# A change to a kernel

A Trainium2 kernel in raw Bass. Each change is traced through the code before it is run; then its result is given, and at the end why.

## The inputs

From the reference program:

~~~python
kernel_name = 'mk_vit_tower_d1_tok_img1024_r4_4554fd'
~~~

The reference program's inputs, by name, type and shape:

~~~text
x: float32 [16, 5, 128, 128]
L0_tok_W: float32 [320, 256]
L0_tok_gamma: float32 [256]
L0_attn_Wq: float32 [256, 1024]
L0_attn_Wk: float32 [256, 1024]
L0_attn_Wv: float32 [256, 1024]
L0_attn_Wg: float32 [256, 1024]
L0_attn_Wa: float32 [256, 16]
L0_attn_ba: float32 [16]
L0_attn_Wo: float32 [1024, 256]
L0_attn_gn_w: float32 [1024]
L0_attn_gn_b: float32 [1024]
L0_ffn_w_router: float32 [256, 8]
L0_ffn_w1: float32 [8, 256, 1024]
L0_ffn_b1: float32 [8, 1024]
L0_ffn_w2: float32 [8, 1024, 256]
L0_ffn_b2: float32 [8, 256]
~~~

## The kernel

This version passes the check below. Parts that the changes do not touch are left out, as marked.

~~~python
from collections import namedtuple
from contextlib import ExitStack
import numpy as np
import concourse.bass as bass
from concourse import mybir
F32 = mybir.dt.float32
F32R = mybir.dt.float32r
I32 = mybir.dt.int32
U32 = mybir.dt.uint32
ALU = mybir.AluOpType
ACT = mybir.ActivationFunctionType
AX = mybir.AxisListType
P = 128
B = 16
S = 256
NS = S // P
C, PATCH, SIDE = 5, 8, 128
FEAT = C * PATCH * PATCH
KT = FEAT // P
KREM = FEAT - KT * P
E = 256
EC = E // P
H, D = 16, 64
DI = H * D
NP = DI // P
X = 8
HID = 1024
HC = HID // P
TOPK = 2
T = B * S
NPR = B // 2
TP = 2 * NS
GC = NP // 2
RING = 4
EPS = 1e-5
BLK = 256
# ... lines 37 to 42 left out
HB = 4
# ... lines 44 to 52 left out
NUM, WT, EX = E, E + 1, E + 3
EW = E + 5
LW = S + P
SP2 = 2 * S
def vit_layer(nc, xT, w_tok, gamma, wq, wk, wv, wg, wa, ba, wo, gn_w, gn_b,
# ... lines 58 to 60 left out
    with ExitStack() as ctx:
        def sb(name, shape, dt=F32):
            return ctx.enter_context(nc.sbuf_tensor(name, shape, dt))
        def sem(name):
            return ctx.enter_context(nc.semaphore(name))
        h_d = nc.dram_tensor("h_scratch", (B, P, NS * E), F32).ap()
# ... lines 67 to 75 left out
        gammaB = sb("gammaB", [P, E])
# ... lines 77 to 81 left out
        gnwh = sb("gnwh", [P, NP])
        gnbh = sb("gnbh", [P, NP])
        with nc.sbuf_tensor("big_w", [P, 20480], F32) as big_w:
            pass
        big_r = sb("big_r", [P, 20480], F32R)
        wsp = [[big_r[:, (2 * i + j) * 2048:(2 * i + j + 1) * 2048].rearrange("p (k n) -> p k n", k=EC)
                for j in range(2)] for i in range(4)]
        wo_sp = [big_r[:, 16384 + j * 2048:16384 + (j + 1) * 2048].rearrange("p (k n) -> p k n", k=NP)
                 for j in range(2)]
# ... lines 91 to 108 stand in the diff
        w1_f = [big_f[:, i * 2048:(i + 1) * 2048] for i in range(2)]
        w2_f = [big_f[:, 4096 + i * 2048:4096 + (i + 1) * 2048] for i in range(2)]
        mid_f = sb("mid_f", [P, max(4096, 2 * BS * (EW + E) + NGEL * BLK)])
        v_sb = mid_f[:, 0:4096].rearrange("p (t n) -> p t n", t=TP)
        rows_f = [mid_f[:, i * BS * EW:(i + 1) * BS * EW].rearrange("p (s n) -> p s n", s=BS) for i in range(2)]
        gel = [mid_f[:, 2 * BS * EW + i * BLK:2 * BS * EW + (i + 1) * BLK] for i in range(NGEL)]
        yo = [mid_f[:, 2 * BS * EW + NGEL * BLK + i * BS * E:2 * BS * EW + NGEL * BLK + (i + 1) * BS * E].rearrange("p (s n) -> p s n", s=BS) for i in range(2)]
        q_s = [sb(f"q_s{i}", [P, SP2]) for i in range(2)]
        k_s = [sb(f"k_s{i}", [P, SP2]) for i in range(2)]
        tq = sb("tq", [P, SP2])
        dec_x = sb("dec_x", [P, RING * 2 * LW])
        rows_u = [x[:, :, :].rearrange("p k n -> p (k n)")[:, 0:BS * EW].rearrange("p (s n) -> p s n", s=BS) for x in (xt, wt)]
        spare = xt[:, :, :].rearrange("p k n -> p (k n)")
        dec = [dec_x[:, i * 2 * LW:(i + 1) * 2 * LW].rearrange("p (h n) -> p h n", h=2) for i in range(RING)]
        att = [sb(f"att{i}", [P, LW]) for i in range(2)]
        h1 = sb("h1", [P, NS, E])
        turned = sb("turned", [P, NS * E])
# ... lines 126 to 128 left out
        h2 = sb("h2", [P, TP, E])
# ... lines 130 to 145 left out
        gm = sb("gm", [P, GC, 2])
        gd = sb("gd", [P, GC, 2])
        gt = sb("gt", [P, GC, 2])
        gr = sb("gr", [P, GC, 2])
        gsc = sb("gsc", [P, GC, 2])
        gbi = sb("gbi", [P, GC, 2])
# ... lines 152 to 185 left out
        b2_sb = [room(256, E), tq[:, E:2 * E]]
# ... lines 187 to 218 left out
        tro = table(1616, NU)
        sel = table(1628, NU)
        padf = table(1640, X)
        padi = sb("padi", [P, X], I32)
        ecol = [table(1712 + i, 1) for i in range(2)]
        wpart = [table(1720 + BS * i, BS) for i in range(2 * TOPK)]
        wsel = [table(1736 + BS * i, BS) for i in range(2)]
        tok = [sb(f"tok{i}", [P, BS], U32) for i in range(2)]
# ... lines 227 to 233 stand in the diff
        v_ps v_done q_ps k_ps g_ps tq_done tk_done tg_done sq_done sk_done s_ps mult_done o_ps o_done gst_done
        gn1_ps gn_step gt2_done gn2_ps gv_done gr_done yn_done gate_done yh_done yl_done
        wo_ps hb_in h2a_done h2_done h2_out b_st b_ve b_rs b_xn x2_ps x2_done lg_ps lg_done top_done topi_done ntop_done
        tope_done trec_done wall_done idxf_done pick_done both_done rk_ps rank_done taken_done rsel_done
        slot_done tail_done scat0 scat1 scat2 scat3 late_out tb1_in tb_in wf_in0 wf_in1 wf_in2 wf_in3 w1_inx tb1
        tb pad_out
        row_in0 row_in1 w1_in0 w1_in1 w2_in0 w2_in1 b_in0 b_in1 xe_ps xe_hi xe_lo w1_hi w1_lo w2_hi w2_lo
        hid_ps gel_done gh_done gl_done y_half y_ps y_done ecol_done wk_done wsel_done y_w added
        """.split()
        M = {n: sem(n) for n in names}
        block = ctx.enter_context(nc.Block())
        def three(part_w, part_x):
            return [(part_w[0], part_x[0]), (part_w[0], part_x[1]), (part_w[1], part_x[0])]
        def f32(ap):
            return ap.bitcast(F32)
        def plain(eng):
            eng.sem_inc(M["passed"])
        def have(eng, name, n):
            if n > 0:
                eng.wait_ge(M[name], n)
        def pair(n):
            return 0 <= n < NPR
# ... lines 256 to 261 left out
                    Blk(2 * q + 1, 1, q, 2 * q + 1 - NF, 4 * q + 2, 4 * q, q - 1, q - 1))
        def four(r):
            n, b, p, w = LAST // 2 + 2 * r, NL + 2 * r, 2 * LAST + 6 * r, NL // 2 + 1
            j = LAST + 4 * r
            before = p - 2 if isinstance(r, int) and r == 0 else p - 1
            return (Blk(j, 0, n, b, p, before, w + r, w + 2 * r),
                    Blk(j + 1, 1, n, None, p + 2, p, w + 2 * r, w + 2 * r),
                    Blk(j + 2, 0, n + 1, b + 1, p + 3, p + 2, r + 1, w + 1 + 2 * r),
                    Blk(j + 3, 1, n + 1, None, p + 5, p + 3, w + 1 + 2 * r, w + 1 + 2 * r))
# ... lines 271 to 276 stand in the diff
        @block.sync
        def _(sp):
            sp.dma_start(wt[:, 0:KT, :], w_tok[0:KT * P, :].rearrange("(k p) n -> p k n", p=P)).then_inc(M["wt_in"], 16)
            sp.dma_start(wt[0:KREM, KT, :], w_tok[KT * P:FEAT, :]).then_inc(M["wt_in"], 16)
            def load_patches(n):
                have(sp, "tok_ps", n)
                image = xT[:, n * S:(n + 1) * S]
                sp.dma_start(xt[:, 0:KT, :], image[0:KT * P, :].rearrange("(k p) n -> p k n", p=P)).then_inc(M["xt_in"], 16)
                sp.dma_start(xt[0:KREM, KT, :], image[KT * P:FEAT, :]).then_inc(M["xt_in"], 16)
            def store_h(n):
                sp.wait_ge(M["s1_h"], NS * (n + 1))
# ... lines 288 to 318 left out
            def load_b2(e, par):
                sp.dma_start(b2_sb[par], b2[bass.ds(e, 1), :].broadcast_to([P, E])).then_inc(M[f"b_in{par}"], 16)
# ... lines 321 to 330 left out
            def first_constants():
                sp.wait_ge(M["tok_ps"], B)
# ... lines 333 to 347 left out
            for dst, src in ((gammaB[:, :], gamma.rearrange("(a n) -> a n", a=1).broadcast_to([P, E])),
# ... lines 349 to 369 left out
            def ahead(p, c, u):
                if c + 2 < NP:
                    load_decay(p, c + 2, u)
                elif pair(p + 1):
                    load_decay(p + 1, c + 2 - NP, u)
            for p in range(NPR):
                for c in range(NP):
                    if pair(p + 1):
# ... lines 378 to 384 left out
                    if c == 0 and pair(p + 1):
                        load_patches(2 * p + 3)
                    if c == 3 and pair(p + 2):
                        load_patches(2 * p + 4)
                    if c in (5, 6) and pair(p - 1):
# ... lines 390 to 408 left out
                have(sp, "wsel_done", j - 1)
                load_early_rows(r, j % 2)
                have(sp, "gel_done", HC * (j - 1))
                if j == 1:
                    sp.wait_ge(M["sk_done"], NP * NPR)
                load_b1(e, j % 2)
                have(sp, "y_done", YB * (j - 1))
                load_b2(e, j % 2)
# ... lines 417 to 423 stand in the diff
                if not (isinstance(k.b, int) and k.b < 2):
                    sp.wait_ge(M["w2_lo"], WQ * (k.b - 1))
                load_w2(e, w2_f[k.par], f"w2_in{k.par}")
            def rows_whole(k):
                e, r = expert(k.j), place(k.j)
                if isinstance(k.b, int) and k.b < 2:
                    sp.wait_ge(M["o_ps"], 2 * NP * NPR)
                sp.wait_ge(M["xe_ps"], EC * (k.j - 1))
                sp.wait_ge(M["wsel_done"], k.j - 1)
                load_rows(r, k.par)
                sp.wait_ge(M["gel_done"], HC * (k.j - 1))
                load_b1(e, k.par)
# ... lines 436 to 439 left out
            def load_whole(k, before):
                weights_whole(k)
                bias2(before)
                rows_whole(k)
# ... lines 444 to 451 left out
            def load_one(k):
                e, r = expert(k.j), place(k.j)
                sp.wait_ge(M["wsel_done"], k.j - 1)
                load_unit(r, 1)
                sp.wait_ge(M["w1_lo"], WQ * NL)
                sp.wait_ge(M["hid_ps"], HC * (k.j - 1))
                load_w1(e, w1_f[1], "w1_in1")
                sp.wait_ge(M["gel_done"], HC * (k.j - 1))
                load_b1(e, 1)
                sp.wait_ge(M["w2_lo"], WQ * NL)
                sp.wait_ge(M["y_ps"], k.j - 1)
# ... lines 463 to 471 stand in the diff
            def pad_list(e):
                at = sp.value_load(padi[0:1, e:e + 1], min_val=e * CAP, max_val=e * CAP + T)
                sp.dma_start(lists_d[bass.ds(at, BLK), :], pad_d).then_inc(M["pad_out"], 16)
            for j in range(1, NF):
                load_next_early(j)
                if j == 1:
                    sp.wait_ge(M["mult_done"], 2 * H * NPR)
                    sp.dma_start(then, then_d.broadcast_to(then.shape)).then_inc(M["tb_in"], 16)
# ... lines 480 to 483 left out
            rows_whole(whole(NF))
# ... lines 485 to 520 left out
        def _(pool):
# ... lines 522 to 536 left out
            def embed_rsqrt(n):
                v = rs1[:, :, :].rearrange("p j s -> p (j s)")
                pool.wait_ge(M["s1_ve"], n + 1)
                pool.tensor_tensor(v, v, mhalf[:, 0:2 * NS], ALU.pow).then_inc(M["s1_rs"], 1)
            def group_rsqrt(g):
                v = gr[:, :, :].rearrange("p c u -> p (c u)")
                pool.wait_ge(M["gv_done"], g + 1)
                pool.tensor_tensor(v, v, mhalf[:, 0:2 * GC], ALU.pow).then_inc(M["gr_done"], 1)
# ... lines 545 to 554 left out
            for p in SPAN:
                main, nxt, post, routed = pair(p), pair(p + 1), pair(p - 1), pair(p - 2)
                for c in range(NP):
                    q, d = (p, c + 1) if c + 1 < NP else (p + 1, 0)
                    if pair(q):
# ... lines 560 to 605 left out
            def two_rounds(r):
                for i, k in enumerate(four(r)):
# ... lines 608 to 611 left out
            add_rows(four(ROUNDS)[0], BS)
            add_rows(four(ROUNDS)[1], 1)
        @block.scalar
        def _(act):
            def keep_xnT(n):
                u = n % 2
                act.wait_ge(M["s1_tps"], n + 1)
                if u == 0:
# ... lines 620 to 625 stand in the diff
                act.activation(za[:, :], zb[:, :], ACT.Abs).then_inc(M["sp_abs"], 1)
                act.wait_ge(M["sp_abs"], p + 1)
                act.activation(za[:, :], za[:, :], ACT.Exp, scale=-1.0).then_inc(M["sp_e"], 1)
                act.wait_ge(M["sp_e"], p + 1)
                act.activation(za[:, :], za[:, :], ACT.Ln, bias=1.0).then_inc(M["sp_l"], 1)
            def xn_hi(p):
                act.wait_ge(M["s1_xnT"], 2 * (p + 1))
                have(act, "g_ps", NP * p)
                act.activation(xn_sp[0][:, :, :].rearrange("p k n -> p (k n)"), xs[:, :, :].rearrange("p k n -> p (k n)"), ACT.Copy).then_inc(M["xh_done"], 1)
            def scaled_h(n):
                act.wait_ge(M["s1_rs"], n + 1)
                act.wait_ge(M["s1_xn"], NS * (n + 1))
                for s in range(NS):
                    act.activation(h1[:, s, :], h1[:, s, :], ACT.Copy, scale=rs1[:, 0, s:s + 1]).then_inc(M["s1_h"], 1)
            def keep_cum(p):
                act.wait_ge(M["ct_ps"], p + 1)
                have(act, "cum_out", 96 * p)
                act.activation(cumT[:, :], bank[6][0:TP * H, 0:P], ACT.Copy).then_inc(M["ct_copied"], 1)
            def weight_hi(i):
                act.wait_ge(M[f"ws_in{i % 3}"], 16 * (i // 3 + 1))
                act.activation(w_parts[i][0].rearrange("p k n -> p (k n)"), stage_w[i % 3], ACT.Copy).then_inc(M["ws_hi"], 1)
# ... lines 647 to 654 left out
            def tanh_g(p, c):
                act.wait_ge(M["g_ps"], NP * p + c + 1)
                if p == 0 and c == GC:
# ... lines 658 to 660 left out
            def keep_v(p, i, source):
                t, n = i % TP, i // TP
                act.wait_ge(M["v_ps"], 2 * TP * p + i + 1)
                have(act, "o_ps", 2 * NP * (p - 1) + (2 * GC if n == 0 else 2 * NP))
                act.activation(v_sb[:, t, n * 512:(n + 1) * 512], bank[source][:, :], ACT.Copy).then_inc(M["v_done"], 1)
            def decay(p, c, u):
                n = 2 * NP * p + 2 * c + u
                act.wait_ge(M["causal"], 2 * (n + 1))
                act.wait_ge(M["ncum_done"], p + 1)
                for hh in range(2):
                    for s, cols in ((0, slice(0, S)), (1, slice(S, LW))):
                        d = dec[n % RING][:, hh, cols]
# ... lines 673 to 679 stand in the diff
                for i in range(2 * j, 2 * j + 2):
                    for u in range(2):
                        o = osb[:, GC * g + i, u * S:(u + 1) * S]
                        act.activation(o, o, ACT.Identity, scale=gsc[:, i, u:u + 1], bias=gbi[:, i, u:u + 1]).then_inc(M["yn_done"], 1)
# ... lines 684 to 690 stand in the diff
                act.wait_ge(M["s1_tps"], min(2 * (n // 2 + 3), B))
                source = 6 if n % 2 == 0 and n < B - 2 else 7
                act.activation(xn2T[:, :, :].rearrange("p k n -> p (k n)"), bank[source][:, :], ACT.Copy).then_inc(M["x2_done"], 1)
            def top_exp(n):
                p, u = n // 2, n % 2
                act.wait_ge(M["ntop_done"], n + 1)
                have(act, "wall_done", p)
                for t in range(NS * u, NS * u + NS):
                    act.activation(tope[:, t, :], top[:, t, :], ACT.Exp, bias=ntop[:, t, :],
                                   accum_out=tsum[:, t, :]).then_inc(M["tope_done"], 1)
            def x_early(j):
# ... lines 702 to 705 left out
                for k in range(EC):
                    act.wait_ge(M["xe_ps"], EC * j + k + 1)
                    act.activation(xe_u[j % 2][:, k, :], bank[k][:, 0:BLK], ACT.Copy).then_inc(M["xe_lo"], 1)
            def x_one(k):
                act.wait_ge(M["hid_ps"], HC * (k.j - 1))
                for i in range(EC):
                    act.wait_ge(M["xe_ps"], EC * k.j + i + 1)
                    act.activation(xe_u[1][:, i, 0:P], bank[i][:, 0:P], ACT.Copy).then_inc(M["xe_lo"], 1)
            def x_hi(k, b_par):
                for i in range(EC):
                    act.wait_ge(M["xe_ps"], EC * k.j + i + 1)
                    act.wait_ge(M["hid_ps"], HC * (k.j - 1))
                    act.activation(xe_sp[b_par][0][:, i, :], bank[i][:, 0:BLK], ACT.Copy).then_inc(M["xe_hi"], 1)
            def w_hi(name, parts, staged, m, n, used, count, q):
# ... lines 720 to 723 left out
                act.activation(parts[0].rearrange("p k n -> p (k n)")[:, cols], staged[:, cols], ACT.Copy).then_inc(M[f"{name}_hi"], 1)
# ... lines 725 to 741 left out
            def hidden_hi(k, c):
                act.wait_ge(M["gel_done"], HC * k.j + c + 1)
                act.wait_ge(M["y_half" if c < HC // 2 else "y_ps"], k.j)
                act.activation(g_sp[0][:, c, :], gel[c % NGEL], ACT.Copy).then_inc(M["gh_done"], 1)
            def last_step(p):
                main, nxt = pair(p), pair(p + 1)
# ... lines 748 to 768 left out
            def step(p, c):
                main, nxt, post, routed = pair(p), pair(p + 1), pair(p - 1), pair(p - 2)
# ... lines 771 to 791 left out
                    affined(p, 0, 0)
                if main:
                    tanh_k(p, c + 1)
                if c == 6 and post:
                    keep_x2(2 * p - 1)
                if main:
                    decay(p, c + 1, 1)
                    if c in (1, 2):
                        keep_v(p, c + 4, 0)
# ... lines 801 to 806 stand in the diff
                if c == 2 and post:
                    y_hi(p - 1, 1, 0)
                if c == 3 and nxt:
                    scaled_h(2 * p + 3)
                if c == 6 and nxt:
                    keep_cum(p + 1)
                if c == 6 and main:
                    affined(p, 0, 1)
                if main:
                    tanh_g(p, c + 1)
            def start(c):
                if c == 0:
                    weight_hi(0)
                if c == 2:
                    weight_hi(1)
                if c == 3:
# ... lines 823 to 828 stand in the diff
                start(c)
                step(-1, c)
            for p in range(NPR):
                for c in range(NP):
                    step(p, c)
            for c in range(1, 5):
                active_early(0, c)
            active_early(0, 5)
            affined(NPR - 1, 1, 0)
# ... lines 838 to 864 left out
            act.wait_ge(M["wo_ps"], 4 * NPR)
            x_hi(first, 0)
            for q in range(WQ):
                w_hi("w2", w2_sp[0], w2_f[0], "w2_in0", 1, "y_ps", 2, q)
            def whole_row(k, b_par, nxt):
                activated(k, 0)
                for c in range(HC):
# ... lines 872 to 876 left out
                    if c >= HC - WQ:
                        w_hi("w2", w2_sp[1 - b_par], w2_f[nxt.par], f"w2_in{nxt.par}", nxt.w2n, "y_ps", k.j, c - (HC - WQ))
# ... lines 879 to 890 left out
            def one_row(k, b_par, after):
                for c in range(HC):
# ... lines 893 to 895 left out
                    if after is not None and c >= HC - WQ:
                        w_hi("w2", w2_sp[b_par], w2_f[0], "w2_in0", after.w2n, "y_ps", k.j - 1, c - (HC - WQ))
# ... lines 898 to 917 left out
            one_row(u0, 1, None)
        @block.tensor
        def _(pe):
            pe.wait_ge(M["wt_in"], 32)
            pe.wait_ge(M["zeroed"], 2)
            def tokens(n):
                pe.wait_ge(M["xt_in"], 32 * (n + 1))
                if n % 2 == 0:
# ... lines 926 to 935 stand in the diff
                pe.wait_ge(M["s1_xn"], NS * (n + 1))
                for k in range(EC):
                    for s in range(NS):
                        mm = pe.transpose(bank[6][:, k * S + s * P:k * S + (s + 1) * P], xn1[:, s, k * P:(k + 1) * P], ident[:, :])
                mm.then_inc(M["s1_tps"], 1)
            def logits(p):
                pe.wait_ge(M["s1_xnT"], 2 * (p + 1))
                for t in range(TP):
                    for k in range(EC):
                        mm = pe.matmul(bank[6][:, t * H:(t + 1) * H], xs[:, k, t * P:(t + 1) * P], wa_sb[:, k, :],
                                       start=(k == 0), stop=(k == EC - 1))
                mm.then_inc(M["s1_aps"], 1)
            def cum(p):
                have(pe, "x2_done", 2 * p - 3)
                pe.wait_ge(M["sp_la"], p + 1)
                pe.matmul(bank[6][:, 0:TP * H], upper[:, :], la[:, :, :].rearrange("p t n -> p (t n)"), start=True, stop=False,
                          skip_group_check=True)
                pe.matmul(bank[6][:, 0:TP * H].rearrange("p (u s n) -> p u s n", u=2, s=NS)[:, :, 1, :], ones[:, :],
                          la[:, 0:TP:NS, :], start=False, stop=True, skip_group_check=True).then_inc(M["cum_ps"], 1)
# ... lines 955 to 958 left out
            def values(p, i, target, free, count):
# ... lines 960 to 962 left out
                for k in range(EC):
                    for j, (wp, xp) in enumerate(three(wsp[2], xn_sp)):
                        mm = pe.matmul(bank[target][:, :], xp[:, k, t * P:(t + 1) * P], wp[:, k, n * 512:(n + 1) * 512],
                                       start=(k == 0 and j == 0), stop=(k == EC - 1 and j == 2))
                mm.then_inc(M["v_ps"], 1)
            def project(target, w, c, m):
                for k in range(EC):
                    for j, (wp, xp) in enumerate(three(wsp[w], xn_sp)):
                        mm = pe.matmul(bank[target][:, :], wp[:, k, c * P:(c + 1) * P], xp[:, k, :],
                                       start=(k == 0 and j == 0), stop=(k == EC - 1 and j == 2))
                mm.then_inc(M[m], 1)
# ... lines 974 to 992 left out
            def scores(p, c, u):
# ... lines 994 to 997 left out
                q, k = (x[c % 2][:, u * S:(u + 1) * S] for x in (q_s, k_s))
                for hh in range(2):
                    r = slice(D * hh, D * hh + D)
                    pe.matmul(bank[4 + hh][:, 0:S], k[r, 0:P], q[r, :], start=True, stop=True)
                for hh in range(2):
                    r = slice(D * hh, D * hh + D)
                    pe.matmul(bank[4 + hh][:, S:LW], k[r, P:S], q[r, P:S], start=True, stop=True).then_inc(M["s_ps"], 1)
            def weighted(p, c, u):
# ... lines 1006 to 1009 left out
                pe.wait_ge(M["v_done"], 2 * TP * p + (0 if c < GC else TP) + NS * (u + 1))
                for hh in range(2):
                    h = 2 * c + hh
                    pe.wait_ge(M["mult_done"], n + hh + 1)
                    pe.matmul(bank[3][D * hh:D * hh + D, u * S:(u + 1) * S], v_sb[:, NS * u, h * D:(h + 1) * D], att[hh][:, 0:S],
                              start=True, stop=False)
                for hh in range(2):
                    h = 2 * c + hh
                    mm = pe.matmul(bank[3][D * hh:D * hh + D, u * S + P:(u + 1) * S], v_sb[:, NS * u + 1, h * D:(h + 1) * D], att[hh][:, S:LW],
                                   start=False, stop=True)
                mm.then_inc(M["o_ps"], 1)
            def gn_mean(p, g, free, count):
                n = 2 * p + g
                have(pe, free, count)
                pe.wait_ge(M["gst_done"], GC * (n + 1))
                pe.matmul(bank[7][:, 0:2 * GC], half[:, :], gst[:, GC * g:GC * g + GC, :, 1], start=True, stop=True).then_inc(M["gn1_ps"], 1)
            def gn_var(p, g):
                n = 2 * p + g
                pe.wait_ge(M["gt2_done"], n + 1)
                pe.matmul(bank[7][:, 0:2 * GC], half[:, :], gt[:, :, :].rearrange("p c u -> p (c u)"), start=True, stop=True).then_inc(M["gn2_ps"], 1)
            def out_proj(p, g, u, target, free, count):
                if p == 0 and g == 0 and u == 0:
                    pe.wait_ge(M["ws_lo"], 5)
                have(pe, free, count)
# ... lines 1034 to 1040 stand in the diff
                mm.then_inc(M["wo_ps"], 1)
            def turn2(n, free, count, target=7):
                u = n % 2
                have(pe, free, count)
                pe.wait_ge(M["b_xn"], NS * (n + 1))
                for k in range(EC):
                    for s in range(NS):
                        mm = pe.transpose(bank[target][:, k * S + s * P:k * S + (s + 1) * P], xn2[:, NS * u + s, k * P:(k + 1) * P], ident[:, :])
                mm.then_inc(M["x2_ps"], 1)
            def route(n):
                pe.wait_ge(M["x2_done"], n + 1)
                have(pe, "gv_done", n + 3 if n % 2 == 0 and n < B - 2 else 0)
                for s in range(NS):
                    for k in range(EC):
                        mm = pe.matmul(bank[7][:, s * X:(s + 1) * X], xn2T[:, k, s * P:(s + 1) * P], wr_sb[:, k, :],
                                       start=(k == 0), stop=(k == EC - 1))
                mm.then_inc(M["lg_ps"], 1)
            def ranks(p, free, count):
# ... lines 1059 to 1061 left out
                pe.matmul(bank[7][:, 0:TP * X], strict[:, :], seen, start=True, stop=False, skip_group_check=True)
                for t in range(1, TP + 1):
                    mm = pe.matmul(bank[7][:, t * X:(TP + 1) * X], ones[:, :], seen[:, 0:(TP + 1 - t) * X], start=False, stop=(t == TP),
                                   skip_group_check=True)
                mm.then_inc(M["rk_ps"], 1)
            def turn_rows(k, rows, pieces):
                pe.wait_ge(M[f"row_in{k.par}"], 16 * (k.n + 1))
                have(pe, "xe_lo", EC * k.j) if isinstance(k.j, int) else pe.wait_ge(M["xe_lo"], EC * k.j)
                for i in range(EC):
                    for s in range(pieces):
                        mm = pe.transpose(bank[i][:, s * P:(s + 1) * P], rows[:, s, i * P:(i + 1) * P], ident[:, :])
                    mm.then_inc(M["xe_ps"], 1)
# ... lines 1074 to 1082 left out
            def early1(j, c):
# ... lines 1084 to 1095 left out
                for i in range(EC):
                    mm = pe.matmul(bank[hbank[c % HB]][:, 0:BLK], w[:, i, c * P:(c + 1) * P], xe_u[j % 2][:, i, :],
                                   start=(i == 0), stop=(i == EC - 1))
                mm.then_inc(M["hid_ps"], 1)
            def early2(j, c):
# ... lines 1101 to 1106 left out
                for s in range(BS):
                    mm = pe.matmul(bank[6][:, s * E:(s + 1) * E], gel_u[c][:, s * P:(s + 1) * P], w[:, c, :],
                                   start=(c == 0 and s == 0), stop=(c == HC - 1), skip_group_check=True)
                if c == HC // 2 - 1:
                    mm.then_inc(M["y_half"], 1)
                if c == HC - 1:
                    mm.then_inc(M["y_ps"], 1)
            def last_step(p):
                main, nxt = pair(p), pair(p + 1)
# ... lines 1116 to 1125 left out
                if pair(p + 2):
# ... lines 1127 to 1144 left out
            def step(p, c):
                main, nxt, post, routed = pair(p), pair(p + 1), pair(p - 1), pair(p - 2)
# ... lines 1147 to 1270 left out
            def layer1(k, b_par, chunks):
# ... lines 1272 to 1274 left out
                for c in chunks:
                    hidden_free(k, c)
                    for i in range(EC):
                        for j, (wp, xp) in enumerate(three(w1_sp[b_par], xe_sp[b_par])):
                            mm = pe.matmul(bank[hbank[c % HB]][:, 0:BLK], wp[:, i, c * P:(c + 1) * P], xp[:, i, :],
                                           start=(i == 0 and j == 0), stop=(i == EC - 1 and j == 2))
                    mm.then_inc(M["hid_ps"], 1)
            def layer2(k, b_par, chunks):
# ... lines 1283 to 1285 left out
                for c in chunks:
                    pe.wait_ge(M["gl_done"], HC * k.b + c + 1)
                    for s in range(BS):
                        for j, (wp, gp) in enumerate(three(w2_sp[b_par], g_sp)):
                            mm = pe.matmul(bank[6][:, s * E:(s + 1) * E], gp[:, c, s * P:(s + 1) * P], wp[:, c, :],
                                           start=(c == 0 and s == 0 and j == 0), stop=(c == HC - 1 and j == 2),
                                           skip_group_check=True)
                mm.then_inc(M["y_half" if c < HC - 1 else "y_ps"], 1)
            def one1(k, chunks):
# ... lines 1295 to 1298 left out
                for c in chunks:
                    hidden_free(k, c)
                    for i in range(EC):
                        mm = pe.matmul(bank[hbank[c % HB]][:, 0:P], w[:, i, c * P:(c + 1) * P], xe_u[1][:, i, 0:P],
                                       start=(i == 0), stop=(i == EC - 1))
                    mm.then_inc(M["hid_ps"], 1)
            def one2(k, chunks):
# ... lines 1306 to 1309 left out
                for c in chunks:
                    pe.wait_ge(M["gel_done"], HC * k.j + c + 1)
                    mm = pe.matmul(bank[6][:, 0:E], gel_1[c], w[:, c, :], start=(c == 0), stop=(c == HC - 1))
                mm.then_inc(M["y_half" if c < HC - 1 else "y_ps"], 1)
# ... lines 1314 to 1361 left out
        def _(dve):
            def embed(n):
                dve.wait_ge(M["tok_ps"], n + 1)
                have(dve, "h_out", 16 * n)
                rows = bank[6][:, :].rearrange("p (s n) -> p s n", s=NS)
                dve.bn_stats(st1[:, :, :].rearrange("p s k -> p (s k)"), rows.rearrange("p s n -> p n s")).then_inc(M["s1_st"], 1)
                dve.wait_ge(M["s1_st"], n + 1)
                for s in range(NS):
                    dve.scalar_tensor_tensor(out=h1[:, s, :], in0=rows[:, s, :], scalar=st1[:, s, 1:2], in1=gammaB[:, :],
                                             op0=ALU.subtract, op1=ALU.mult).then_inc(M["s1_u"], 1)
                have(dve, "s1_h", NS * n)
                dve.tensor_scalar(rs1[:, 0, :], st1[:, :, 2], 1.0 / E, EPS, ALU.mult, ALU.add).then_inc(M["s1_v0"], 1)
                dve.wait_ge(M["s1_v0"], n + 1)
                dve.tensor_scalar(eps0[:, :], rs1[:, 0, :], EPS, None, ALU.mult).then_inc(M["s1_v1"], 1)
                dve.wait_ge(M["s1_u"], NS * (n + 1))
                dve.bn_stats(st1u[:, :, :].rearrange("p s k -> p (s k)"), h1[:, :, :].rearrange("p s n -> p n s")).then_inc(M["s1_st2"], 1)
                dve.wait_ge(M["s1_st2"], n + 1)
                dve.wait_ge(M["s1_v1"], n + 1)
                dve.scalar_tensor_tensor(out=rs1[:, 1, :], in0=st1u[:, :, 2], scalar=1.0 / E, in1=eps0[:, :],
                                         op0=ALU.mult, op1=ALU.add).then_inc(M["s1_ve"], 1)
            def embed_norm(n):
                dve.wait_ge(M["s1_rs"], n + 1)
                have(dve, "s1_tps", n)
                have(dve, "lg_ps", 2 * (n // 2 - 2))
# ... lines 1386 to 1391 stand in the diff
                dve.tensor_tensor(zb[:, :].rearrange("p (t n) -> p t n", t=TP), bank[6][:, 0:TP * H].rearrange("p (t n) -> p t n", t=TP),
                                  baB[:, :].rearrange("p (a n) -> p a n", a=1).broadcast_to([P, TP, H]), ALU.add).then_inc(M["s1_z"], 1)
                dve.wait_ge(M["s1_z"], p + 1)
                dve.tensor_scalar(zm[:, :], zb[:, :], 0.0, None, ALU.max).then_inc(M["sp_m"], 1)
            def log_decay(p):
                dve.wait_ge(M["sp_l"], p + 1)
                dve.wait_ge(M["sp_m"], p + 1)
                have(dve, "cum_ps", p)
                dve.scalar_tensor_tensor(out=la[:, :, :].rearrange("p t n -> p (t n)"), in0=zm[:, :], scalar=-1.0,
                                         in1=za[:, :], op0=ALU.mult, op1=ALU.subtract).then_inc(M["sp_la"], 1)
# ... lines 1402 to 1408 left out
            def xn_lo(p):
                dve.wait_ge(M["xh_done"], p + 1)
                dve.tensor_tensor(xn_sp[1][:, :, :].rearrange("p k n -> p (k n)"), xs[:, :, :].rearrange("p k n -> p (k n)"),
                                  f32(xn_sp[0][:, :, :].rearrange("p k n -> p (k n)")), ALU.subtract).then_inc(M["xl_done"], 1)
            def weight_lo(i):
                dve.wait_ge(M["ws_hi"], i + 1)
                dve.tensor_tensor(w_parts[i][1].rearrange("p k n -> p (k n)"), stage_w[i % 3],
                                  f32(w_parts[i][0].rearrange("p k n -> p (k n)")), ALU.subtract).then_inc(M["ws_lo"], 1)
# ... lines 1417 to 1435 left out
            def head_stats(p, c):
                dve.wait_ge(M["o_done"], NP * p + c + 1)
                dve.bn_stats(gst[:, c, :, :].rearrange("p u k -> p (u k)"), osb[:, c, :].rearrange("p (u n) -> p n u", u=2)).then_inc(M["gst_done"], 1)
            def spread(p, g):
                n = 2 * p + g
                cs = slice(GC * g, GC * g + GC)
                dve.wait_ge(M["gn1_ps"], n + 1)
                dve.tensor_copy(gm[:, :, :].rearrange("p c u -> p (c u)"), bank[7][:, 0:2 * GC]).then_inc(M["gn_step"], 1)
                dve.wait_ge(M["gn_step"], 6 * n + 1)
                dve.wait_ge(M["gst_done"], GC * (n + 1))
                dve.tensor_tensor(gd[:, :, :], gst[:, cs, :, 1], gm[:, :, :], ALU.subtract).then_inc(M["gn_step"], 1)
# ... lines 1447 to 1450 left out
                dve.scalar_tensor_tensor(out=gt[:, :, :], in0=gst[:, cs, :, 2], scalar=1.0 / S, in1=gt[:, :, :],
                                         op0=ALU.mult, op1=ALU.add).then_inc(M["gt2_done"], 1)
            def affine(n):
                dve.wait_ge(M["gn2_ps"], n + 1)
                dve.tensor_scalar(gr[:, :, :].rearrange("p c u -> p (c u)"), bank[7][:, 0:2 * GC], 16 * EPS, None, ALU.add).then_inc(M["gv_done"], 1)
            def affine_steps(p, g):
                n = 2 * p + g
                w, b = (x[:, GC * g:GC * g + GC].rearrange("p (c a) -> p c a", a=1).broadcast_to([P, GC, 2]) for x in (gnwh, gnbh))
                dve.wait_ge(M["gr_done"], n + 1)
                have(dve, "yn_done", 4 * GC * p if g == 0 else 4 * GC * p + 2 * GC)
# ... lines 1461 to 1463 left out
                dve.wait_ge(M["gn_step"], 6 * n + 5)
                dve.tensor_tensor(gbi[:, :, :], b, gd[:, :, :], ALU.subtract).then_inc(M["gn_step"], 1)
            def gated(p, g, j):
                cs = slice(GC * g + 2 * j, GC * g + 2 * j + 2)
                dve.wait_ge(M["yn_done"], 4 * GC * p + 2 * GC * g + 4 * (j + 1))
                dve.wait_ge(M["tg_done"], NP * p + GC * g + 2 * j + 2)
                dve.scalar_tensor_tensor(out=osb[:, cs, :], in0=tg[:, cs, :], scalar=1.0, in1=osb[:, cs, :],
                                         op0=ALU.add, op1=ALU.mult).then_inc(M["gate_done"], 1)
# ... lines 1472 to 1478 stand in the diff
                h = h2[:, NS * u:NS * u + NS, :].rearrange("p s n -> p (s n)")
                dve.tensor_tensor(h, bank[((7, 3) if p < NPR - 1 else (6, 7))[u]][:, :], h, ALU.add).then_inc(M["h2a_done"], 1)
            def residual(n):
                p, u = n // 2, n % 2
                dve.wait_ge(M["wo_ps"], 4 * p + 3 + u)
                dve.wait_ge(M["h2a_done"], n + 1)
                rows = h2[:, NS * u:NS * u + NS, :]
                h = rows.rearrange("p s n -> p (s n)")
# ... lines 1487 to 1490 left out
                dve.tensor_scalar(rs[:, u, :], st[:, u, :, 2], 1.0 / E, EPS, ALU.mult, ALU.add).then_inc(M["b_ve"], 1)
            def normed(n):
# ... lines 1493 to 1496 left out
                for s in range(NS):
                    dve.tensor_scalar(xn2[:, NS * u + s, 0:E], h2[:, NS * u + s, :], st[:, u, s, 1:2], rs[:, u, s:s + 1], ALU.subtract, ALU.mult).then_inc(M["b_xn"], 1)
# ... lines 1499 to 1565 left out
            def first_tables():
# ... lines 1567 to 1584 left out
                t1(dve.tensor_tensor(f_1, nb1, cb1, ALU.subtract))
                t1(dve.tensor_scalar(f_1, f_1, float(N1), 0.0, ALU.add, ALU.max))
                dve.tensor_tensor(f_1, f_1, nb1, ALU.min).then_inc(M["tb1"], 1)
            def last_tables():
# ... lines 1589 to 1605 left out
                tb(dve.tensor_tensor(w_2, fx[:, 1:X + 1], fo[:, 0:X], ALU.subtract))
# ... lines 1607 to 1614 left out
                tb(dve.tensor_tensor(w_o, fo[:, 1:X + 1], fo[:, 0:X], ALU.subtract))
# ... lines 1616 to 1643 left out
            def keep_y(k, pieces):
# ... lines 1645 to 1647 left out
                dve.tensor_tensor(yo[k.par][:, 0:pieces, :], bank[6][:, 0:pieces * E].rearrange("p (s n) -> p s n", s=pieces),
                                  b2_sb[k.par].rearrange("p (a n) -> p a n", a=1).broadcast_to([P, pieces, E]), ALU.add).then_inc(M["y_done"], 1)
            def w_lo(name, parts, staged, b, q):
                dve.wait_ge(M[f"{name}_hi"], WQ * b + q + 1)
                cols = slice(q * 2048 // WQ, (q + 1) * 2048 // WQ)
                hi, lo = (part.rearrange("p k n -> p (k n)")[:, cols] for part in parts)
                dve.tensor_tensor(lo, staged[:, cols], f32(hi), ALU.subtract).then_inc(M[f"{name}_lo"], 1)
            def x_lo(k, b_par):
                for i in range(EC):
                    dve.wait_ge(M["xe_hi"], EC * k.b + i + 1)
                    dve.tensor_tensor(xe_sp[b_par][1][:, i, :], bank[i][:, 0:BLK], f32(xe_sp[b_par][0][:, i, :]), ALU.subtract).then_inc(M["xe_lo"], 1)
            def hidden_lo(k, c):
                dve.wait_ge(M["gh_done"], HC * k.b + c + 1)
                dve.tensor_tensor(g_sp[1][:, c, :], gel[c % NGEL], f32(g_sp[0][:, c, :]), ALU.subtract).then_inc(M["gl_done"], 1)
            def last_step(p):
                main, nxt, post = pair(p), pair(p + 1), pair(p - 1)
# ... lines 1664 to 1686 left out
            def step(p, c):
                main, nxt, post, routed = pair(p), pair(p + 1), pair(p - 1), pair(p - 2)
# ... lines 1689 to 1735 left out
                        affine(2 * p - 1)
                    if nxt:
                        embed(2 * p + 2)
                    if p == NPR - 1:
                        first_tables()
                if c == 1:
                    if post:
                        gated(p - 1, 1, 0)
# ... lines 1744 to 1749 stand in the diff
                    if nxt:
                        embed(2 * p + 3)
                if c == 3:
                    if nxt:
                        embed_norm(2 * p + 3)
                    if post:
                        y_lo(p - 1, 1, 1)
                if c == 4 and nxt:
                    decay_logits(p + 1)
                if c == 5:
                    if main:
# ... lines 1761 to 1766 stand in the diff
            dve.memset(xt[KREM:P, KT, :], 0.0).then_inc(M["zeroed"], 1)
# ... lines 1768 to 1773 stand in the diff
            dve.wait_ge(M["g_in"], 16 * 7)
            dve.tensor_scalar(gnwh[:, :], gnw[:, :], 0.5, None, ALU.mult).then_inc(M["gnh"], 1)
            dve.tensor_scalar(gnbh[:, :], gnb[:, :], 0.5, None, ALU.mult).then_inc(M["gnh"], 1)
            dve.wait_ge(M["gnh"], 3)
            for p in range(NPR):
                for c in range(NP):
                    step(p, c)
            p = NPR - 1
# ... lines 1782 to 1818 left out
            for q in range(WQ):
                w_lo("w2", w2_sp[0], w2_f[0], 0, q)
            def whole_row(k, b_par, before, nxt):
                for c in range(HC):
# ... lines 1823 to 1825 left out
                    if c >= HC - WQ:
                        w_lo("w2", w2_sp[1 - b_par], w2_f[nxt.par], k.b + 1, c - (HC - WQ))
# ... lines 1828 to 1842 left out
            def one_row(k, b_par, before, after):
                keep_y(before, BS)
                row_tails(k, rows_f[1], 1)
                if after is not None:
                    x_lo(after, b_par)
                    for q in range(WQ):
                        w_lo("w2", w2_sp[b_par], w2_f[0], after.b, q)
# ... lines 1850 to 1903 left out
def kernel(**inputs):
# ... lines 1905 to 1911 left out
    out = nc.dram_tensor("out_0", (B, S, E), F32, kind="ExternalOutput").ap()
# ... lines 1913 to 1915 left out
~~~

## The check

Each version is built for the chip and then run in the instruction-level simulator with its race detector on. The run must end, and the outputs must be finite and agree with the reference within bounds. A version can fail by a data race, a semaphore race, a deadlock, NaN or inf, wrong values, a read of memory that it has not written, or a refusal by the build. The simulator fills memory that was never written with NaN and refuses most reads of bytes that still belong to an earlier tile.

## Change 1, to the kernel above

~~~diff
--- before.py
+++ after.py
@@ -91,18 +91,26 @@
         def parts(first, size, chunks):
             return [big_r[:, f:f + size].rearrange("p (k n) -> p k n", k=chunks) for f in first]
         ys = [sb(f"y_sp{j}", [P, 2048], F32R) for j in range(2)]
-        y_sp = [y[:, :].rearrange("p (k n) -> p k n", k=GC) for y in ys]
+        y_hi_sp = ys[1][:, :].rearrange("p (k n) -> p k n", k=GC)
         w1_sp = [parts((0, 2048), 2048, EC), parts((10240, 14336), 2048, EC)]
-        w2_sp = [parts((4096, 6144), 2048, HC), [y[:, :].rearrange("p (k n) -> p k n", k=HC) for y in ys]]
+        w2_sp = [parts((4096, 6144), 2048, HC), [y[:, :].rearrange("p (k n) -> p k n", k=HC) for y in (ys[1], ys[0])]]
         g_sp = parts((8192, 12288), HC * BLK, HC)
         xe_sp = [parts((f, f + 512), EC * BLK, EC) for f in (16384, 17408)]
         wf = [[big_w[:, a:a + 2048] for a in ab]
               for ab in ((8192, 10240), (4096, 6144), (12288, 14336), (10240, 8192))]
         w1_x = big_w[:, 18432:20480]
         xn_sp = [sb(f"xn_sp{j}", [P, EC, SP2], F32R) for j in range(2)]
+        with nc.sbuf_tensor("xt_lo", [P, KT + 1, S], F32R) as xt_lo:
+            pass
         xt = sb("xt", [P, KT + 1, S])
+        with nc.sbuf_tensor("wt_lo", [P, KT + 1, E], F32R) as wt_lo:
+            pass
         wt = sb("wt", [P, KT + 1, E])
+        xt_hi, wt_hi = (ys[0][:, i * (KT + 1) * S:(i + 1) * (KT + 1) * S].rearrange("p (k n) -> p k n", k=KT + 1) for i in range(2))
+        with nc.sbuf_tensor("big_lo", [P, 8192], F32R) as big_lo:
+            pass
         big_f = sb("big_f", [P, 8192])
+        olo = big_lo[:, 4096:8192].rearrange("p (k n) -> p k n", k=NP)
         stage_w = [big_f[:, i:i + 2048] for i in (0, 2048, 6144)]
         tg = big_f[:, 0:4096].rearrange("p (k n) -> p k n", k=NP)
         osb = big_f[:, 4096:8192].rearrange("p (k n) -> p k n", k=NP)
@@ -227,7 +235,7 @@
         bank = [ctx.enter_context(nc.psum_tensor(f"bank{i}", [P, 512], F32)) for i in range(8)]
         names = """
         passed mh_done zeroed c_in c_sum ws_in0 ws_in1 ws_in2 ws_hi ws_lo wt_in g_in
-        xt_in tok_ps s1_st s1_u s1_v0 s1_v1 s1_st2 s1_ve s1_rs s1_h s1_xn
+        xt_in xth_done xtl_done wth_done wtl_done tok_ps s1_st s1_u s1_v0 s1_v1 s1_st2 s1_ve s1_rs s1_h s1_xn
         s1_tps s1_xnT s1_aps s1_z h_out sp_abs sp_e sp_l sp_m sp_la gnh
         xh_done xl_done cum_ps cc_done ncum_done ct_ps ct_copied cum_out
         dec_in0 dec_in1 dec_in2 dec_in3 causal exp_done
@@ -271,6 +279,7 @@
         ROUNDS = NU // 2
         SCAT = 16 * NS * TOPK
         EARLY = 5
+        WHOLE = 2
         SPAN = range(-2, NPR)
         W_ATT = [wv, wq, wk, wg, wo]
         w_parts = [wsp[2], wsp[0], wsp[1], wsp[3], wo_sp]
@@ -417,7 +426,7 @@
             def weights_whole(k):
                 e = expert(k.j)
                 if isinstance(k.b, int) and k.b < 2:
-                    sp.wait_ge(M["yl_done"], 4 * NPR - 2 + 2 * k.b)
+                    sp.wait_ge(M["wo_ps"], 4 * NPR - 2 + 2 * k.b)
                 else:
                     sp.wait_ge(M["w1_lo"], WQ * (k.b - 1))
                 load_w1(e, w1_f[k.par], f"w1_in{k.par}")
@@ -463,9 +472,9 @@
                 load_w2(e, w2_f[1], "w2_in1")
             def load_pair(one, nxt, after, parity):
                 load_one(one)
-                rows_whole(nxt)
                 weights2_ahead(nxt)
                 bias2(one)
+                rows_whole(nxt)
                 if after is not None:
                     weights1_ahead(after, parity)
                 bias2(nxt)
@@ -620,6 +629,15 @@
                     have(act, "xl_done", n // 2)
                     have(act, "s1_aps", n // 2)
                 act.activation(xs[:, :, u * S:(u + 1) * S], bank[6][:, :].rearrange("p (k n) -> p k n", k=EC), ACT.Copy).then_inc(M["s1_xnT"], 1)
+            def patches_hi(n):
+                act.wait_ge(M["xt_in"], 32 * (n + 1))
+                act.wait_ge(M["tok_ps"], n)
+                act.activation(xt_hi[:, 0:KT, :], xt[:, 0:KT, :], ACT.Copy).then_inc(M["xth_done"], 1)
+                act.activation(xt_hi[0:KREM, KT, :], xt[0:KREM, KT, :], ACT.Copy).then_inc(M["xth_done"], 1)
+            def token_weights_hi():
+                act.wait_ge(M["wt_in"], 32)
+                act.wait_ge(M["zeroed"], 2)
+                act.activation(wt_hi, wt[:, :, :], ACT.Copy).then_inc(M["wth_done"], 1)
             def softplus(p):
                 act.wait_ge(M["s1_z"], p + 1)
                 have(act, "sp_la", p)
@@ -673,7 +691,7 @@
                         act.activation(d, d, ACT.Exp, bias=ncum[p % 2][:, NS * u + s, 2 * c + hh:2 * c + hh + 1]).then_inc(M["exp_done"], 1)
             def keep_o(p, c):
                 act.wait_ge(M["o_ps"], 2 * NP * p + 2 * c + 2)
-                have(act, "yl_done", 4 * (p - 1) + c // 2 + 1)
+                have(act, "wo_ps", 4 * (p - 1) + 2 * (c // GC) + 2)
                 act.activation(osb[:, c, :], bank[3][:, :], ACT.Copy).then_inc(M["o_done"], 1)
             def affined(p, g, j):
                 act.wait_ge(M["gn_step"], 6 * (2 * p + g + 1))
@@ -684,7 +702,7 @@
             def y_hi(p, g, j):
                 act.wait_ge(M["gate_done"], 4 * p + 2 * g + j + 1)
                 have(act, "wo_ps", 2 * (2 * p + g))
-                act.activation(y_sp[0][:, 2 * j:2 * j + 2, :], osb[:, GC * g + 2 * j:GC * g + 2 * j + 2, :], ACT.Copy).then_inc(M["yh_done"], 1)
+                act.activation(y_hi_sp[:, 2 * j:2 * j + 2, :], osb[:, GC * g + 2 * j:GC * g + 2 * j + 2, :], ACT.Copy).then_inc(M["yh_done"], 1)
             def keep_x2(n):
                 act.wait_ge(M["x2_ps"], n + 1)
                 have(act, "lg_ps", n)
@@ -801,6 +819,10 @@
                 if c == 0 and routed:
                     top_exp(2 * p - 4)
                     top_exp(2 * p - 3)
+                if c == 1 and main and nxt:
+                    patches_hi(2 * p + 3)
+                if c == 5 and main and pair(p + 2):
+                    patches_hi(2 * p + 4)
                 if c == 1 and nxt:
                     keep_xnT(2 * p + 2)
                     scaled_h(2 * p + 2)
@@ -823,6 +845,8 @@
                     weight_hi(2)
                 if c == 5:
                     weight_hi(3)
+                    token_weights_hi()
+                    patches_hi(2)
                 if c == 6:
                     weight_hi(4)
             for c in range(NP):
@@ -926,10 +950,19 @@
                     have(pe, "ct_copied", n // 2)
                 else:
                     pe.wait_ge(M["s1_xnT"], n)
-                for s in range(NS):
-                    for k in range(KT + 1):
-                        mm = pe.matmul(bank[6][:, s * E:(s + 1) * E], xt[:, k, s * P:(s + 1) * P], wt[:, k, :],
-                                       start=(s == 0 and k == 0), stop=(k == KT), skip_group_check=True)
+                if n < WHOLE:
+                    for s in range(NS):
+                        for k in range(KT + 1):
+                            mm = pe.matmul(bank[6][:, s * E:(s + 1) * E], xt[:, k, s * P:(s + 1) * P], wt[:, k, :],
+                                           start=(s == 0 and k == 0), stop=(k == KT), skip_group_check=True)
+                else:
+                    pe.wait_ge(M["xtl_done"], 2 * (n - WHOLE + 1))
+                    pe.wait_ge(M["wtl_done"], 3)
+                    for s in range(NS):
+                        for k in range(KT + 1):
+                            for j, (wp, xp) in enumerate(three((wt_hi, wt_lo), (xt_hi, xt_lo))):
+                                mm = pe.matmul(bank[6][:, s * E:(s + 1) * E], xp[:, k, s * P:(s + 1) * P], wp[:, k, :],
+                                               start=(s == 0 and k == 0 and j == 0), stop=(k == KT and j == 2), skip_group_check=True)
                 mm.then_inc(M["tok_ps"], 1)
             def turn(n):
                 pe.wait_ge(M["s1_u"], NS * (n + 1))
@@ -1034,7 +1067,7 @@
                 pe.wait_ge(M["yl_done"], 4 * p + 2 * g + 2)
                 for j in range(GC):
                     for s in range(NS):
-                        for q, (wp, yp) in enumerate(three(wo_sp, y_sp)):
+                        for q, (wp, yp) in enumerate(three(wo_sp, (y_hi_sp, olo[:, GC * g:GC * g + GC, :]))):
                             mm = pe.matmul(bank[target][:, s * E:(s + 1) * E], yp[:, j, u * S + s * P:u * S + (s + 1) * P], wp[:, GC * g + j, :],
                                            start=(j == 0 and s == 0 and q == 0), stop=(j == GC - 1 and q == 2),
                                            skip_group_check=True)
@@ -1386,6 +1419,16 @@
                 for s in range(NS):
                     dve.tensor_scalar(xn1[:, s, :], h1[:, s, :], st1u[:, s, 1:2], rs1[:, 1, s:s + 1],
                                       ALU.subtract, ALU.mult).then_inc(M["s1_xn"], 1)
+            def patches_lo(n):
+                dve.wait_ge(M["xth_done"], 2 * (n - WHOLE + 1))
+                dve.tensor_tensor(xt_lo[:, 0:KT, :], xt[:, 0:KT, :], f32(xt_hi[:, 0:KT, :]), ALU.subtract).then_inc(M["xtl_done"], 1)
+                dve.tensor_tensor(xt_lo[0:KREM, KT, :], xt[0:KREM, KT, :], f32(xt_hi[0:KREM, KT, :]), ALU.subtract).then_inc(M["xtl_done"], 1)
+            def token_weights_lo():
+                dve.wait_ge(M["wth_done"], 1)
+                dve.wait_ge(M["tok_ps"], WHOLE)
+                for x in (xt_hi, xt_lo):
+                    dve.tensor_copy(x[KREM:P, KT, :], xt[KREM:P, KT, :]).then_inc(M["wtl_done"], 1)
+                dve.tensor_tensor(wt_lo[:, :, :], wt[:, :, :], f32(wt_hi), ALU.subtract).then_inc(M["wtl_done"], 1)
             def decay_logits(p):
                 dve.wait_ge(M["s1_aps"], p + 1)
                 have(dve, "sp_abs", p)
@@ -1472,7 +1515,7 @@
             def y_lo(p, g, j):
                 cs = slice(GC * g + 2 * j, GC * g + 2 * j + 2)
                 dve.wait_ge(M["yh_done"], 4 * p + 2 * g + j + 1)
-                dve.tensor_tensor(y_sp[1][:, 2 * j:2 * j + 2, :], osb[:, cs, :], f32(y_sp[0][:, 2 * j:2 * j + 2, :]), ALU.subtract).then_inc(M["yl_done"], 1)
+                dve.tensor_tensor(olo[:, cs, :], osb[:, cs, :], f32(y_hi_sp[:, 2 * j:2 * j + 2, :]), ALU.subtract).then_inc(M["yl_done"], 1)
             def first_half(p, u):
                 dve.wait_ge(M["wo_ps"], 4 * p + u + 1)
                 dve.wait_ge(M["hb_in"], 16 * (p + 1))
@@ -1744,6 +1787,8 @@
                     if routed:
                         keep_ranks(p - 2)
                         weigh(p - 2)
+                    if main and nxt:
+                        patches_lo(2 * p + 3)
                 if c == 2:
                     if post:
                         gated(p - 1, 1, 1)
@@ -1761,6 +1806,8 @@
                         affine(2 * p)
                     if nxt:
                         log_decay(p + 1)
+                    if main and pair(p + 2):
+                        patches_lo(2 * p + 4)
                 if c == 6 and main:
                     gated(p, 0, 0)
             dve.memset(wt[KREM:P, KT, :], 0.0).then_inc(M["zeroed"], 1)
@@ -1768,6 +1815,9 @@
             dve.memset(taken[:, :], 0.0).then_inc(M["gnh"], 1)
             dve.wait_ge(M["c_in"], 64)
             for c in range(NP):
+                if c == 6:
+                    token_weights_lo()
+                    patches_lo(2)
                 if c in (1, 3, 4, 6, 7):
                     weight_lo({1: 0, 3: 1, 4: 2, 6: 3, 7: 4}[c])
                 step(-1, c)
~~~

### Trace

1. The hunks in order.
   - Layout: `y_hi_sp` takes `ys[1]`, and `w2_sp[1]` becomes (`ys[1]`, `ys[0]`). `xt_lo`, `wt_lo` and `big_lo` are F32R tensors released just before `xt`, `wt` and `big_f`. `xt_hi` and `wt_hi` lie in `ys[0]`. `olo` is the upper half of `big_lo`.
   - Names: semaphores `xth_done xtl_done wth_done wtl_done`, constant `WHOLE = 2`.
   - SP: `weights_whole` waits on `wo_ps`. `load_pair` moves `rows_whole(nxt)` later.
   - ACT: `patches_hi` and `token_weights_hi` are added. `keep_o` waits on `wo_ps`. `y_hi` writes `y_hi_sp`. Calls come at c 1, at c 5 and in `start(5)`.
   - PE: `tokens` uses three F32R products for n >= 2. `out_proj` reads `olo`.
   - DVE: `patches_lo` and `token_weights_lo` are added. `y_lo` writes `olo`. Calls come at c 1, at c 5 and before `step(-1, 6)`.

2. Sizes. FEAT is 320, so KT is 2 and KREM is 64. One patch block is 3*256 = 768 columns. `xt_hi` is `ys[0]` columns 0 to 767 and `wt_hi` is 768 to 1535, inside 2048. Each released tensor has the size of its successor: 768 columns for `xt` and `wt`, 8192 for `big_f`. The kernel already pairs `big_w` with `big_r` this way. So `xt_lo` is `xt`, `wt_lo` is `wt` and `olo` is `osb` in bytes, with no growth in space.

3. Do all 128 partitions of the F32R operands have writers? `patches_hi` fills chunks 0 and 1, and rows 0:64 of chunk 2. `for x in (xt_hi, xt_lo)` copies the zeros of rows 64:128, for both parts. Later loads write `xt[0:KREM, KT, :]` only, so the zeros persist. `wt_hi` copies the full `wt` after `zeroed` reaches 2. `wt_lo` covers the full block. Each F32R input is written through an F32R output, in SBUF, with matching start partitions 0 or 64. Nothing is read unwritten.

4. Can the in-place lows destroy a live operand? `tokens(0)` and `tokens(1)` read F32 `xt` and `wt`. `token_weights_lo` waits `tok_ps` 2, which completes both. `patches_lo(2)` follows it and waits `xth_done` 2; `patches_hi(2)` had waited `tok_ps` 2 and `xt_in` 96. The subtraction reads and writes exactly the same addresses, with no shifted overlap, so the port-order hazard the Trainium skill describes for partly overlapping operands (VectorE: DVE Perf Modes) does not arise.

5. Counts for n. `patches_hi` and `patches_lo` each add 2. For n = 2 the waits are `xth_done` 2 and `xtl_done` 2. At p = 0 the calls are n = 3 (c 1) and n = 4 (c 5); at p = 6 the only one is n = 15, because `pair(8)` is false. The first call of p = 5 is 13 and the second is 14. The full order is 2 to 15 on both engines. For n = 15 the waits are 28 and 28 after 14 calls. `wtl_done` receives 1+1+1 = 3 from one engine. These counts agree.

6. Reload of `xt`. `load_patches(n)` waits `tok_ps` n, so `tokens(n-1)` has completed; it had waited on both lows, which had waited on both highs. So ACT and DVE reads of image n-1 precede the load. `patches_hi(n)` overwrites `xt_hi` after `tok_ps` n. No unordered pair remains between these accesses and the reload.

7. Does `tokens` come before its splits somewhere? `tokens(2)` also waits `ct_copied` 1, from `keep_cum(0)` at ACT c 6 of p = -1. The splits for 2 stand at ACT c 5 and before DVE `step(-1, 6)`, which is earlier. Likewise `tokens(2p+4)` follows `keep_cum(p+1)` at c 6, while its splits are at c 5. `tokens(2p+3)` waits `s1_xnT` 2p+3, supplied by `keep_xnT(2p+2)`, which ACT issues right after `patches_hi(2p+3)`. That split needs only `tokens(2p+2)` and a load. On DVE, `patches_lo(2p+3)` follows `keep_ranks(p-2)`; the PE place of `ranks` is left out, so that relation is not decided by printed lines. `embed(2p+3)` at DVE c 2 comes after the split.

8. Output projection. `y_lo` waits `yh_done`, so ACT has finished reading `osb` for those two chunks. It writes `olo[:, cs]` over them. `out_proj` waits `yl_done` 4p+2g+2: both halves of group g. It reads `olo[:, GC*g:GC*g+GC]`, index j 0 to 3, matching `y_hi_sp` j. `y_hi` guards `y_hi_sp` with `wo_ps` 4p+2g. For p = 3, g = 1 this is 14: all earlier projections.

9. `keep_o` now overwrites live `olo`. The wait is 4(p-1)+2 for c 0 to 3 and 4(p-1)+4 for c 4 to 7. `first_half` waits 4p+u+1 and `residual` waits 4p+3+u, so the increments run group 0 for both u, then group 1 for both u. At p = 1, c = 0 the wait is 2; at c = 4 it is 4; at p = 7, c = 7 it is 28. Each covers exactly the readers of that group. At p = 0 the values are -2 and 0, both skipped.

10. Can this stronger wait make a cycle? `keep_o(p, 4)` needs group 1 of p-1 projected. Its inputs are `gated(p-1, 1, 1)` at DVE c 2 and `y_lo(p-1, 1, 1)` at c 3, both before c 4. `keep_x2(2p-1)` at ACT c 6 already needs that projection, its residual and its transpose. Thus the projection lies near c 4 or 5. If it stood behind `weighted(p, 5, 0)` on PE it would close a cycle, since bank 3 needs `keep_o(p, 4)`. The PE `step` body is left out. For group 0, u = 1 uses bank 3 (`(7, 3)[u]`), the attention output bank, which suggests a place between `weighted(p, 7)` and `weighted(p+1, 0)`. No cycle is shown.

11. `weights_whole`. For k.b = 0 the wait is `wo_ps` 30: group 0 of the last pair done, while `w1_f[0]` and `w2_f[0]` cover `tg` and `olo` chunks 0 to 3. For k.b = 1 it is 32, and columns 2048:4096 and 6144:8192 hold group 1. The bytes agree. The old `yl_done` wait would no longer protect PE reads, and it is gone.

12. `load_pair`. `rows_whole(nxt)` waits for `xe_ps`, `wsel_done` and `gel_done` of the row before `one`. `bias2` and `weights2_ahead` are left out. The analogous early bias load waits `y_done` of a still older row, and the load counters are per buffer. The reorder shows no cycle.

13. `ys[0]` later. `w2_sp[1]` gets its first split after ACT waits `wo_ps` 4*NPR; the last `tokens` and projection are behind that. PE, ACT and DVE all index the same `w2_sp`, so the swap is consistent.

14. Values. The three products omit only low times low, the form used by the other projections; the first two images stay in F32. The start flag clears bank 6 once per n at s = 0, k = 0, j = 0. The Trainium skill (PSUM) says a later write without the flag overwrites where the bit is clear, so the s = 1 columns begin correctly.

15. Weighing. The riskiest access is `keep_o` overwriting `olo`; the grouped `wo_ps` wait closes the race. What remains is a possible cycle through unprinted PE order at c 4 to 5 or around `ranks`. No printed line shows a fault, so a pass is forecast.

Verdict before the run: it passes the check (chance of passing: 77 in 100).

### Result

The version passed the check. It also gave the right result on a Trainium2 chip.

## Why change 1 passed

A near version read memory that it had not written, or went out of bounds:

~~~text
RuntimeError: Attempt to read data for sbuf tensor xt (id: 27) accessed memory that's potentially conflicting with
  - xt_lo (line 103, 
~~~

From that version to this one:

~~~diff
--- before.py
+++ after.py
@@ -280,4 +280,5 @@
         SCAT = 16 * NS * TOPK
         EARLY = 5
+        WHOLE = 2
         SPAN = range(-2, NPR)
         W_ATT = [wv, wq, wk, wg, wo]
@@ -632,5 +633,6 @@
                 act.wait_ge(M["xt_in"], 32 * (n + 1))
                 act.wait_ge(M["tok_ps"], n)
-                act.activation(xt_hi, xt[:, :, :], ACT.Copy).then_inc(M["xth_done"], 1)
+                act.activation(xt_hi[:, 0:KT, :], xt[:, 0:KT, :], ACT.Copy).then_inc(M["xth_done"], 1)
+                act.activation(xt_hi[0:KREM, KT, :], xt[0:KREM, KT, :], ACT.Copy).then_inc(M["xth_done"], 1)
             def token_weights_hi():
                 act.wait_ge(M["wt_in"], 32)
@@ -949,5 +951,5 @@
                 else:
                     pe.wait_ge(M["s1_xnT"], n)
-                if n < 2:
+                if n < WHOLE:
                     for s in range(NS):
                         for k in range(KT + 1):
@@ -955,6 +957,6 @@
                                            start=(s == 0 and k == 0), stop=(k == KT), skip_group_check=True)
                 else:
-                    pe.wait_ge(M["xtl_done"], n - 1)
-                    pe.wait_ge(M["wtl_done"], 1)
+                    pe.wait_ge(M["xtl_done"], 2 * (n - WHOLE + 1))
+                    pe.wait_ge(M["wtl_done"], 3)
                     for s in range(NS):
                         for k in range(KT + 1):
@@ -1419,9 +1421,12 @@
                                       ALU.subtract, ALU.mult).then_inc(M["s1_xn"], 1)
             def patches_lo(n):
-                dve.wait_ge(M["xth_done"], n - 1)
-                dve.tensor_tensor(xt_lo[:, :, :], xt[:, :, :], f32(xt_hi), ALU.subtract).then_inc(M["xtl_done"], 1)
+                dve.wait_ge(M["xth_done"], 2 * (n - WHOLE + 1))
+                dve.tensor_tensor(xt_lo[:, 0:KT, :], xt[:, 0:KT, :], f32(xt_hi[:, 0:KT, :]), ALU.subtract).then_inc(M["xtl_done"], 1)
+                dve.tensor_tensor(xt_lo[0:KREM, KT, :], xt[0:KREM, KT, :], f32(xt_hi[0:KREM, KT, :]), ALU.subtract).then_inc(M["xtl_done"], 1)
             def token_weights_lo():
                 dve.wait_ge(M["wth_done"], 1)
-                dve.wait_ge(M["tok_ps"], 2)
+                dve.wait_ge(M["tok_ps"], WHOLE)
+                for x in (xt_hi, xt_lo):
+                    dve.tensor_copy(x[KREM:P, KT, :], xt[KREM:P, KT, :]).then_inc(M["wtl_done"], 1)
                 dve.tensor_tensor(wt_lo[:, :, :], wt[:, :, :], f32(wt_hi), ALU.subtract).then_inc(M["wtl_done"], 1)
             def decay_logits(p):
~~~

The easiest place to break is the pad block, rows 64 to 127 of chunk `KT`. `xt_lo` occupies the bytes of `xt`, and each later image reloads only `xt[0:KREM, KT, :]` there. In the near version `patches_lo` wrote `xt_lo[:, :, :]`, so the pad passed to `xt_lo`. The next `patches_hi` read `xt[:, :, :]`, whose pad had not been rewritten under `xt`. The message names exactly that: a read of `xt` over memory of `xt_lo`. The pair is likely `patches_hi(3)` after `patches_lo(2)`.

Here `act.activation(xt_hi[0:KREM, KT, :], xt[0:KREM, KT, :], ACT.Copy)` stays inside what the load rewrites. `patches_lo` is cut to the same rows. The pad is copied once, in `for x in (xt_hi, xt_lo)`: `xt_hi` first, then `xt_lo` in place, which is the last read of the pad as `xt`. The counts follow: two increments per image, and `wtl_done` 3.

The deciding rule comes from the check and the message: the simulator refuses most reads of bytes last written under another tensor's name. On the chip the near version's pad would hold 0 - 0 = 0, so likely no harm; not run.

The trace in hindsight. The forecast was right. Step 3 decided it: it names the pad copy "for both parts" and the reload of `xt[0:KREM, KT, :]` only. It argues that "the zeros persist", which settles the bytes but not whose name they carry. The trace never asks whether `patches_hi` reads `xt` bytes last written as `xt_lo`, the fault of the near version. Step 15 names `keep_o` over `olo` as the riskiest access; its recounted waits, 2, 4 and 28, hold. Steps 7, 10 and 12 rested on left-out lines: the place of `ranks`, the PE `step` body, and `bias2` with `weights2_ahead`. The pass settles those deadlock doubts.

To carry over. When a low part is written in place over its source under a second tensor name, compare the rows each later load rewrites with the rows the next read takes under the source name. Constant pad rows can be copied once and then kept out of the repeated reads under the source name.
